# A change to a kernel

A Trainium2 kernel in raw Bass. Each change is traced through the code before it is run; then its result is given, and at the end why.

## The inputs

From the reference program:

~~~python
kernel_name = 'mk_gnn_ffn_d1_gnn_r16_3cc95a'
~~~

The reference program's inputs, by name, type and shape:

~~~text
x: float32 [625, 768]
src: int32 [10000]
dst: int32 [10000]
L0_gnn_W1: float32 [768, 768]
L0_gnn_b1: float32 [768]
L0_gnn_W2: float32 [768, 768]
L0_gnn_b2: float32 [768]
L0_ffn_ln1_g: float32 [768]
L0_ffn_ln1_b: float32 [768]
L0_ffn_ln2_g: float32 [768]
L0_ffn_ln2_b: float32 [768]
L0_ffn_Wq: float32 [12, 768, 64]
L0_ffn_Wk: float32 [12, 768, 64]
L0_ffn_Wv: float32 [12, 768, 64]
L0_ffn_Wp: float32 [768, 768]
L0_ffn_bp: float32 [768]
L0_ffn_Wg: float32 [768, 8]
L0_ffn_W1: float32 [8, 768, 3072]
L0_ffn_b1: float32 [8, 3072]
L0_ffn_W2: float32 [8, 3072, 768]
L0_ffn_b2: float32 [8, 768]
~~~

## The kernel

This version passes the check below. Parts that the changes do not touch are left out, as marked.

~~~python
from contextlib import ExitStack
import concourse.bass as bass
from concourse import mybir
F32 = mybir.dt.float32
F32R = mybir.dt.float32r
BF16 = mybir.dt.bfloat16
F16 = mybir.dt.float16
I32 = mybir.dt.int32
U32 = mybir.dt.uint32
ALU = mybir.AluOpType
ACT = mybir.ActivationFunctionType
AX = mybir.AxisListType.X
N, D = 625, 768
NE = 10000
H, HS = 12, 64
E, DF = 8, 3072
EPS = 1e-5
P = 125
C = N // P
HALF = 314
NP = 2 * HALF
DC = D // 128
HB = D // 2
PAIRS = H // 2
BIG = 4096
DECODE_BUSY, DEG_BUSY = 40, 10
EC = NE // P
EU = 4
GROUPS = [8, 8, EC // EU - 16]
RADIX = 4096
CAP = 128
K_OVER = N // CAP
TILES = E + K_OVER
CH = 3 * D
FCH = DF // (CH // DC)
FW = CH // DC
JW = FW // 128
SCH = 2 * FCH
AHEAD = 3
SLOTS = 4
RAWS = 4
GNN1, GNN2, WV, WQ, WK, WP = range(6)
FRONT = 12
PAIR_FRONT = {(0, 1): 8, (0, 3): 9, (1, 1): 10}
F_SLOTS, F_RAWS = 3, 2
F_SLOT = (0, 1, 2, 0, 1, 2, 0, 3, 1, 2, 0, 1)
E_SLOT = 2
def pairs(hi_lo_a, hi_lo_b):
    (ah, al), (bh, bl) = hi_lo_a, hi_lo_b
    return ((ah, bh), (ah, bl), (al, bh))
def build(nc, x, src, dst, gW1, gb1, gW2, gb2, ln1_g, ln1_b, ln2_g, ln2_b,
          Wq, Wk, Wv, Wp, bp, Wg, W1, b1, W2, b2, out):
    ctx = ExitStack()
    with ctx:
        def sb(name, shape, dt, stack=ctx):
            return stack.enter_context(nc.sbuf_tensor(name, shape, dt))
        def sem(name):
            return ctx.enter_context(nc.semaphore(name))
        def region(name, size, *variants):
            made = {}
            for variant in variants:
                with ExitStack() as s:
                    for n, shape, dt in variant:
                        made[n] = sb(n, shape, dt, s)
            sb(name, [128, size], F32)
            return made
        x1_d = nc.dram_tensor("x1_d", (N, D), F32, kind="Internal").ap()
        xf_d = nc.dram_tensor("xf_d", (N, D), F32, kind="Internal").ap()
        hs_d = nc.dram_tensor("hs_d", ((TILES + 1) * CAP, D), F32, kind="Internal").ap()
        ys_d = nc.dram_tensor("ys_d", ((TILES + 1) * CAP, D), F32, kind="Internal").ap()
# ... lines 71 to 73 left out
        before = sb("before", [P, P], BF16)
# ... lines 75 to 108 left out
        RB = 7680
# ... lines 110 to 143 left out
        S, ohs, ohd = R0["S"], R0["ohs"], R0["ohd"]
# ... lines 145 to 154 left out
        Sd = (R2["Sh"], R2["Sl"])
        k_ = (R2["kh"], R2["kl"])
        x2, base = R2["x2"], R2["base"]
        xs, tmp, b1r = R3["xs"], R3["tmp"], R3["b1r"]
# ... lines 159 to 163 left out
        ps = ctx.enter_context(nc.psum_tensor("ps", [128, 8, 512], F32))
        def two(b, rows_=128):
            return ps[0:rows_, b:b + 2, 0:HALF]
        def wide(b, rows_):
            return ps[0:rows_, b:b + 2, 0:HB]
        def halves(t):
            return t.rearrange("p (a b) -> p a b", a=2)
        def blocks(b, rows_, n, width=128):
            flat = ps[0:rows_, b:b + 2, :].rearrange("p a b -> p (a b)")
            return flat[:, 0:n * 128].rearrange("p (n w) -> p n w", w=128)[:, :, 0:width]
        def turned_parts(u):
            c, nb = u % C, min(u % C + 1, 4)
            parts = [(blocks(4 + u % 2, P, nb, P), 0, nb)]
            if c == 4:
                parts.append((ps[0:P, 6:7, 384:384 + P], 4, 1))
            return parts
        def score_banks(u):
            h, c = divmod(u, C)
            return (c + 2 * (h % 2)) % 4
        def score_rows(u):
            b = score_banks(u)
            if u % C < 4:
                return ps[0:P, b, :]
            return ps[0:P, b:b + 2, :].rearrange("p a b -> p (a b)")
        UNITS = H * C
# ... lines 189 to 196 left out
        s_var, s_root = sem("variances_made"), sem("roots_made")
        s_vec, s_act = sem("vector_steps"), sem("scalar_steps")
        s_ef, s_oh, s_ohused = sem("edge_columns"), sem("onehots_made"), sem("onehots_used")
        s_cint, s_cdec, s_cadd = sem("counts_read"), sem("counts_decoded"), sem("counts_added")
# ... lines 201 to 210 left out
        s_tr, s_trh, s_trl, s_pv, s_pvh, s_pvl = (sem(n) for n in (
            "probs_turned", "probs_hi", "probs_lo", "heads_done", "heads_hi", "heads_lo"))
        s_ptz = sem("probs_padded")
        s_wp, s_x2, s_base, s_n2, s_n2T, s_h2T, s_gate = (sem(n) for n in (
            "attn_projected", "x2_made", "base_made", "n2_made", "n2_turned", "h2T_made", "gates_done"))
# ... lines 216 to 232 left out
        def wview(t):
            return t[:, :].rearrange("p (c f) -> p c f", c=3)
        class Count:
            def __init__(self, eng, s):
                self.eng, self.s, self.n = eng, s, 0
            def __call__(self, ins):
                self.n += 1
                ins.then_inc(self.s, 1)
                self.eng.wait_ge(self.s, self.n)
        def split(n):
            return (s_flo0, n) if n <= F_SLOTS else (s_flo, n - F_SLOTS)
        USED = {GNN1: (s_xw, C), GNN2: (s_xw, 2 * C), WV: (s_pj, C), WQ: (s_pj, C + PAIRS),
                WK: (s_pj, C + 2 * PAIRS), WP: (s_wp, C)}
        def slot_free(n):
            earlier = [m for m in range(n) if F_SLOT[m] == F_SLOT[n]]
            return USED[earlier[-1] // 2] if earlier else (s_agg, 2 * DC) if n >= F_SLOTS else None
        def raw_value(n):
            total = 0
            for m in range(n % F_RAWS, n + 1, F_RAWS):
                total += 48 if m // 2 in (WQ, WK, WV) else 16
            return total
        FULL = [raw_value(FRONT - 2), raw_value(FRONT - 1), 0, 0]
        block = ctx.enter_context(nc.Block())
        @block.sync
        def _(sp):
# ... lines 258 to 267 left out
            for n in range(FRONT):
# ... lines 269 to 272 left out
                if m in (WQ, WK, WV):
                    for c in range(3):
                        sp.dma_start(wview(r)[:, c, :].rearrange("p (h s) -> p h s", h=H),
                                     head(mats[m])[3 * half + c]).then_inc(s_raw[n % F_RAWS], 16)
                else:
                    sp.dma_start(wview(r), mat(mats[m])[:, 3 * half:3 * half + 3, :]
# ... lines 279 to 308 left out
        def _(g):
            step = Count(g, s_pool)
            gp = nc.gpsimd
            gp.iota(iota16[:, :], pattern=[[1, 626]], base=0, channel_multiplier=0,
                    allow_small_or_imprecise_dtypes=True).then_inc(s_const, 1)
            step(gp.memset(ident[:, :], 0.0))
            gp.affine_select(out=ident[:, :], in_=ident[:, :], compare_op=ALU.not_equal, fill=1.0,
# ... lines 316 to 331 left out
            gp.iota(iota8[:, :], pattern=[[1, E]], base=0, channel_multiplier=0,
                    allow_small_or_imprecise_dtypes=True).then_inc(s_const, 1)
            gp.iota(capk[:, :], pattern=[[CAP, K_OVER]], base=CAP, channel_multiplier=0,
                    allow_small_or_imprecise_dtypes=True).then_inc(s_const, 1)
            def add_counts(gr):
                g.wait_ge(s_cdec, gr + 1)
                gp.tensor_tensor(S[:, :, 0:HALF], S[:, :, 0:HALF], clo[:, :, :], ALU.add)
                gp.tensor_tensor(S[:, :, HALF:NP], S[:, :, HALF:NP], chi[:, :, :], ALU.add).then_inc(s_cadd, 1)
# ... lines 340 to 359 left out
            g.dma_start(tok(xf_d), xf[:, :, :]).then_inc(s_xfst, 16)
            g.wait_ge(s_sc, UNITS)
            g.wait_ge(s_xfst, 16)
            g.wait_ge(s_x1st, 16)
# ... lines 364 to 372 left out
            for c in range(C):
                g.indirect_dma_start(out=hs_d[:, :], out_offset=bass.IndirectOffsetOnAxis(ap=slot[:, c:c + 1], axis=0),
                                     in_=n2[:, c, :], in_offset=None).then_inc(s_scat, 16)
            g.wait_ge(s_scat, 16 * C)
            g.dma_start(hs[0:CAP, :], hs_d[0:CAP, :]).then_inc(s_hs, 16)
            g.wait_ge(s_base, C)
            for c in range(C):
                g.indirect_dma_start(out=x2[:, c, :], out_offset=None, in_=b2[:, :],
                                     in_offset=bass.IndirectOffsetOnAxis(ap=eidx[:, c:c + 1], axis=0)
                                     ).then_inc(s_b2g, 16)
            def tile(t):
                g.wait_ge(s_hgT, t + 1)
                g.dma_start(hs[0:CAP, :], hs_d[bass.ds((t + 1) * CAP, CAP), :]).then_inc(s_hs, 16)
                g.wait_ge(s_yev, 2 * t + 2)
                g.dma_start(ys_d[bass.ds(t * CAP, CAP), :], ysb[0:CAP, :]).then_inc(s_yst, 16)
# ... lines 388 to 398 left out
            for c in range(C):
                g.indirect_dma_start(out=x2[:, c, :], out_offset=None, in_=ys_d[:, :],
                                     in_offset=bass.IndirectOffsetOnAxis(ap=slot1[:, c:c + 1], axis=0)
                                     ).then_inc(s_yg, 16)
            g.wait_ge(s_yg, 16 * C)
        @block.scalar
        def _(a):
            act = nc.scalar
            def hi(out_, in_, s, func=ACT.Copy):
                act.activation(out_, in_, func).then_inc(s, 1)
            roots = [0]
            def root_of(n=1):
                roots[0] += 1
                a.wait_ge(s_var, roots[0])
                act.activation(root[:, 0:n], var[:, 0:n], ACT.Sqrt).then_inc(s_root, 1)
            def front(n):
                if n >= F_SLOTS:
                    a.wait_ge(*slot_free(n))
                a.wait_ge(s_raw[n % F_RAWS], raw_value(n))
                hi(front_w[F_SLOT[n]][0][:, :], raw[n % F_RAWS][:, :], s_fhi)
# ... lines 419 to 423 left out
            for g in range(len(GROUPS)):
# ... lines 425 to 428 left out
                if g == 0:
                    front(0)
                    a.wait_ge(s_misc, 1)
                    act.activation(lnT[:, :], ps[:, 6, 0:4 * DC], ACT.Copy).then_inc(s_miscev, 1)
                    act.activation(b1T[:, :], ps[:, 6, 128:320], ACT.Copy).then_inc(s_miscev, 1)
                if g == 1:
                    front(1)
            for c in range(C):
                a.wait_ge(s_S, C)
                act.activation(Sd[0][:, c, :], S[:, c, :], ACT.Copy).then_inc(s_Shi, 1)
            root_of(C)
            root_of(C)
            for c in range(C):
                a.wait_ge(s_ln0, c + 1)
                hi(xn[0][:, c, :], tmp[:, c % 2, :], s_xnh)
            front(2)
            def agg(r):
                for m in range(DC):
                    a.wait_ge(s_agg, r * DC + m + 1)
                    if not r and not m:
                        a.wait_ge(s_Slo, C)
                        a.wait_ge(s_zero, 16 * (TILES + 1 + K_OVER))
                    hi(halves(ag[0][:, m, :]), two(2 * (m % 2)), s_aggh)
            agg(0)
            for c in range(C):
                a.wait_ge(s_t, c + 1)
                hi(xn[0][:, c, :], tmp[:, c % 2, :], s_hh)
            front(3)
            front(4)
            agg(1)
            def h_turned(c):
                a.wait_ge(s_n1T, c + 1)
                if c >= 2:
                    a.wait_ge(s_hTl, c - 1)
                for m in range(DC):
                    act.activation(aff[c % 2][:, m, :], blocks(2 * (c % 2), 128, DC, P)[:, m, :], ACT.Identity,
                                   scale=lnT[:, m:m + 1], bias=lnT[:, DC + m:DC + m + 1]).then_inc(s_aff, 1)
                a.wait_ge(s_aff, DC * (c + 1))
                hi(hT[0][:, :, c * P:(c + 1) * P], aff[c % 2][:, :, :], s_hTh)
            def v_out(c):
                a.wait_ge(s_pj, c + 1)
                if not c:
                    a.wait_ge(s_x1st, 16)
                hi(v[0][:, c, :].rearrange("p (a b) -> p a b", a=2), wide(4 + 2 * (c % 2), P), s_pjh)
            for i in range(C + 1):
                root_of(2)
                if i >= 3:
                    h_turned(i - 3)
                if i == 4:
                    front(5)
            h_turned(3)
            v_out(0)
            h_turned(4)
            v_out(1)
            front(6)
            v_out(2)
            front(7)
            v_out(3)
            v_out(4)
            def pair_out(r, m):
                a.wait_ge(s_pj, C + r * PAIRS + m + 1)
                if not r and not m:
                    a.wait_ge(s_xfst, 16)
                hi(halves((q, k_)[r][0][:, m, :]), two(2 * (m % 2)), s_pjh)
            for r in range(2):
                for m in range(PAIRS):
                    pair_out(r, m)
                    if (r, m) in PAIR_FRONT:
                        front(PAIR_FRONT[r, m])
            front(11)
            def split_hi(n, t):
                if isinstance(t, int) and n < SLOTS:
                    a.wait_ge(*USED[WK if n == 0 else WP])
                else:
                    a.wait_ge(s_used, SCH * t + n + 1 - SLOTS)
                a.wait_ge(s_raw[n % RAWS], (SCH // RAWS * 16) * t + FULL[n % RAWS] + 16 * (n // RAWS + 1))
                hi(whi[n % SLOTS][:, :], raw[n % RAWS][:, :], s_mhi)
            def turned(u):
                h, c = divmod(u, C)
                a.wait_ge(s_tr, u + 1)
                if u == 0:
                    a.wait_ge(s_ptz, 1)
                elif c == 0 and h or c == 2 and h:
                    a.wait_ge(s_pv, 2 * h - 1 + c // 2)
                for place, b0, nb in turned_parts(u):
                    ins = act.activation(pT[0][:, b0:b0 + nb, c * P:(c + 1) * P], place, ACT.Copy)
                ins.then_inc(s_trh, 1)
            def head_out(h):
                r0 = 64 * (h % 2)
                a.wait_ge(s_pv, 2 * h + 2)
                hi(halves(q[0][r0:r0 + 64, h // 2, :]), ps[r0:r0 + 64, 6:8, 0:HALF], s_pvh)
            for i in range(UNITS + 5):
                if 3 <= i < UNITS + 3:
                    turned(i - 3)
                if i < UNITS:
                    c = i % C
                    n = (c + 1) * P + (c + 1) % 2
# ... lines 526 to 528 left out
                    act.activation(pr[:, i % 3, 0:n], score_rows(i)[:, 0:n], ACT.Exp, bias=negmax[:, i % 2, :],
                                   scale=float(D) ** -0.5, accum_out=ssum[:, i % 2, :]).then_inc(s_ex, 1)
                if i >= 9 and (i - 9) % C == 0:
                    head_out((i - 9) // C)
            split_hi(0, 0)
            def h2_turned(c):
                a.wait_ge(s_n2T, c + 1)
                for m in range(DC):
                    act.activation(h2T[:, m, c * P:(c + 1) * P], blocks(0, 128, DC, P)[:, m, :], ACT.Identity,
                                   scale=lnT[:, 2 * DC + m:2 * DC + m + 1],
                                   bias=lnT[:, 3 * DC + m:3 * DC + m + 1]).then_inc(s_h2T, 1)
            for c in range(C):
                if c == C - 1:
                    split_hi(1, 0)
                root_of()
                if c >= 1:
                    h2_turned(c - 1)
# ... lines 546 to 549 left out
            def tile_in(n_in, n_a):
                a.wait_ge(s_hgT, n_in)
                for m in range(DC):
                    act.activation(hgf[:, m, :], blocks(6, 128, DC, CAP)[:, m, :], ACT.Identity,
                                   scale=lnT[:, 2 * DC + m:2 * DC + m + 1],
                                   bias=lnT[:, 3 * DC + m:3 * DC + m + 1]).then_inc(s_hga, 1)
                a.wait_ge(s_hga, n_a)
                hi(hg[0][:, :, :], hgf[:, :, :], s_hgh)
            tile_in(1, DC)
            def tile(t, first):
                for k in range(SCH):
                    if k == 0:
                        for n in range(3 if first else 0, 3):
                            split_hi(n, t)
                        if not first:
                            a.wait_ge(s_used, SCH * t)
                            a.wait_ge(s_yst, 16 * t)
# ... lines 567 to 578 left out
                    if k == FCH + 2:
                        tile_in(t + 2, DC * t + 2 * DC)
            tile(0, True)
            with a.Fori(1, E) as t:
                tile(t, False)
# ... lines 584 to 592 left out
        def _(d):
            dve = nc.vector
            step = Count(d, s_vec)
            def lo(out_, in_, hi_, s, relu=False):
                if relu:
                    dve.scalar_tensor_tensor(out_, in_, 0.0, hi_, ALU.max, ALU.subtract).then_inc(s, 1)
                else:
                    dve.tensor_tensor(out_, in_, hi_, ALU.subtract).then_inc(s, 1)
            def front(n):
                d.wait_ge(s_fhi, n + 1)
                w_hi, w_lo = front_w[F_SLOT[n]]
                lo(w_lo[:, :], raw[n % F_RAWS][:, :], w_hi[:, :], s_flo)
            def rsqrt(in_, by, op, out_, n):
                rsqrts[0] += 1
                dve.tensor_scalar(var[:, 0:n], in_, by, None, op).then_inc(s_var, 1)
                d.wait_ge(s_root, rsqrts[0])
                step(dve.reciprocal(root[:, 0:n], root[:, 0:n]))
                step(dve.tensor_tensor(newt[:, 0:n], root[:, 0:n], root[:, 0:n], ALU.mult))
                step(dve.tensor_tensor(newt[:, 0:n], newt[:, 0:n], var[:, 0:n], ALU.mult))
                step(dve.tensor_scalar(newt[:, 0:n], newt[:, 0:n], -0.5, 1.5, ALU.mult, ALU.add))
                step(dve.tensor_tensor(out_, newt[:, 0:n], root[:, 0:n], ALU.mult))
            rsqrts = [0]
            def norm(out_, in_):
                dve.bn_stats(stats[:, 0, 0, :], in_[:, 0:HB])
                step(dve.bn_stats(stats[:, 0, 1, :], in_[:, HB:D]))
                step(dve.bn_aggr(mv[:, :], stats[:, 0, :, :]))
                rsqrt(mv[:, 1:2], EPS, ALU.add, rstd[:, :], 1)
                return dve.tensor_scalar(out_, in_, mv[:, 0:1], rstd[:, :], ALU.subtract, ALU.mult)
# ... lines 621 to 624 left out
            step(dve.tensor_copy(ef[:, 0:2, :], ei[:, :, :]))
            step(dve.tensor_scalar(ef[:, 2, :], ef[:, 1, :], float(HALF), None, ALU.is_ge))
            step(dve.scalar_tensor_tensor(ef[:, 3, :], ef[:, 2, :], -float(HALF), ef[:, 1, :], ALU.mult, ALU.add))
            step(dve.tensor_scalar(ef[:, 2, :], ef[:, 2, :], float(RADIX - 1), 1.0, ALU.mult, ALU.add))
            def onehots(i, first):
                for j in range(EU):
                    at = bass.ds(i * EU + j, 1)
                    if not first:
                        d.wait_ge(s_ohused, EU * i + j - (EU - 1))
                    dve.tensor_scalar(ohs[:, j, :], iota16[:, :], ef[:, 0, at], None, ALU.is_equal)
                    dve.tensor_scalar(ohd[:, j, :], iota16[:, 0:HALF], ef[:, 3, at], ef[:, 2, at],
                                      ALU.is_equal, ALU.mult).then_inc(s_oh, 1)
            def decode(g):
                d.wait_ge(s_cint, g + 1)
                if g:
                    d.wait_ge(s_cadd, g)
                dve.tensor_scalar(clo[:, :, :], cint[:, :, :], RADIX - 1, None, ALU.bitwise_and)
                dve.tensor_scalar(chi[:, :, :], cint[:, :, :], 12, None, ALU.logical_shift_right).then_inc(s_cdec, 1)
            d.wait_ge(s_const, 9)
            dve.tensor_copy(onesr[:, :], onesb[:, 0:2]).then_inc(s_busy, 1)
            at = 0
            for g, steps in enumerate(GROUPS):
                if g == 0:
                    onehots(0, True)
                    with d.Fori(1, steps) as i:
                        onehots(i, False)
                else:
                    with d.Fori(at, at + steps) as i:
                        onehots(i, False)
# ... lines 654 to 674 left out
            deg = ps[0:P, 5, 0:2 * C].rearrange("p (c o) -> p c o", o=2)[:, :, 0]
            dve.tensor_scalar(dtmp[:, 0, :], deg, 0.0, None, ALU.is_gt)
            rsqrt(deg, 1.0, ALU.max, dtmp[:, 1, :], C)
            step(dve.tensor_tensor(dinv[:, :], dtmp[:, 0, :], dtmp[:, 1, :], ALU.mult))
            dve.tensor_tensor(rx[:, 1, :], rx[:, 0, :], dinv[:, :], ALU.mult).then_inc(s_dinv, 1)
            step(dve.reduce_max(mv[:, 0:1], deg, AX))
            dve.tensor_scalar(big[:, 0:1], mv[:, 0:1], float(BIG), None, ALU.is_ge).then_inc(s_big, 1)
            d.wait_ge(s_dinv, 1)
            for c in range(C + 1):
# ... lines 684 to 694 left out
            def agg(r):
                for m in range(DC):
                    d.wait_ge(s_aggh, r * DC + m + 1)
                    lo(halves(ag[1][:, m, :]), two(2 * (m % 2)), halves(ag[0][:, m, :]), s_aggl)
            agg(0)
            d.wait_ge(s_bc, 32)
            for c in range(C):
# ... lines 702 to 707 left out
                d.wait_ge(s_tb, c + 1)
                dve.tensor_scalar(tmp[:, c % 2, :], tmp[:, c % 2, :], 0.0, dinv[:, c:c + 1], ALU.max, ALU.mult
                                  ).then_inc(s_t, 1)
                d.wait_ge(s_hh, c + 1)
                lo(xn[1][:, c, :], tmp[:, c % 2, :], xn[0][:, c, :], s_hl)
            front(3)
            front(4)
            agg(1)
            d.wait_ge(s_xb, C)
            def h_turned(c):
                rows_ = slice(c * P, (c + 1) * P)
                d.wait_ge(s_hTh, c + 1)
                lo(hT[1][:, :, rows_], aff[c % 2][:, :, :], hT[0][:, :, rows_], s_hTl)
            def v_out(c):
                d.wait_ge(s_pjh, c + 1)
                lo(v[1][:, c, :].rearrange("p (a b) -> p a b", a=2), wide(4 + 2 * (c % 2), P),
                   v[0][:, c, :].rearrange("p (a b) -> p a b", a=2), s_pjl)
            for i in range(C + 1):
                if i < C:
                    d.wait_ge(s_xw, C + i + 1)
                    dve.scalar_tensor_tensor(xs[:, i, :].rearrange("p (a b) -> p a b", a=2), wide(4 + 2 * (i % 2), P),
                                             dinv[:, i:i + 1], xs[:, i, :].rearrange("p (a b) -> p a b", a=2),
                                             ALU.mult, ALU.add).then_inc(s_x1, 1)
                norms = [(1, xf[:, i - 1, :], n1[:, i - 1, :], s_n1)] if i else []
                norms += [(0, xs[:, i, :], xf[:, i, :], s_xf)] if i < C else []
                for k, in_, _, _ in norms:
                    if k == 0:
                        d.wait_ge(s_x1, i + 1)
                    elif i:
                        d.wait_ge(s_xf, i)
                    for half in range(2):
                        ins = dve.bn_stats(stats[:, k, half, :], in_[:, half * HB:(half + 1) * HB])
                step(ins)
                for k, _, _, _ in norms:
                    ins = dve.bn_aggr(mvx[:, k, :], stats[:, k, :, :])
                step(ins)
                k0, k1 = min(n[0] for n in norms), max(n[0] for n in norms) + 1
                rsqrt(mvx[:, k0:k1, 1], EPS, ALU.add, rx[:, 0, k0:k1], k1 - k0)
                d.wait_ge(s_vec, step.n)
                for k, in_, out_, s_ in norms:
                    dve.tensor_scalar(out_, in_, mvx[:, k, 0:1], rx[:, 0, k:k + 1], ALU.subtract, ALU.mult
                                      ).then_inc(s_, 1)
                if i >= 3:
                    h_turned(i - 3)
                if i == 4:
                    front(5)
            h_turned(3)
            v_out(0)
            h_turned(4)
            for i in range(2):
                dve.memset(hT[i][:, :, N:NP].bitcast(F32), 0.0).then_inc(s_pad, 1)
            v_out(1)
            front(6)
            v_out(2)
            front(7)
            v_out(3)
            v_out(4)
            def pair_out(r, m):
                d.wait_ge(s_pjh, C + r * PAIRS + m + 1)
                lo(halves((q, k_)[r][1][:, m, :]), two(2 * (m % 2)), halves((q, k_)[r][0][:, m, :]), s_pjl)
            for r in range(2):
                for m in range(PAIRS):
                    pair_out(r, m)
                    if (r, m) in PAIR_FRONT:
                        front(PAIR_FRONT[r, m])
            front(11)
            d.wait_ge(s_pj, 2 * PAIRS + C)
            for i in range(2):
                for b in range(1, C, 2):
                    dve.memset(pT[i][:, b, b * P - 1:b * P].bitcast(F32), 0.0)
                last = dve.memset(pT[i][:, :, N:NP].bitcast(F32), 0.0)
            last.then_inc(s_ptz, 1)
            def turned(u):
                c = u % C
                d.wait_ge(s_trh, u + 1)
                cols = slice(c * P, (c + 1) * P)
                for place, b0, nb in turned_parts(u):
                    ins = dve.tensor_tensor(pT[1][:, b0:b0 + nb, cols], place,
                                            pT[0][:, b0:b0 + nb, cols], ALU.subtract)
                ins.then_inc(s_trl, 1)
            def head_out(h):
                r0 = 64 * (h % 2)
                d.wait_ge(s_pvh, h + 1)
                lo(halves(q[1][r0:r0 + 64, h // 2, :]), ps[r0:r0 + 64, 6:8, 0:HALF],
                   halves(q[0][r0:r0 + 64, h // 2, :]), s_pvl)
            for i in range(UNITS + 5):
                if i < UNITS:
                    c = i % C
                    n = (c + 1) * P + (c + 1) % 2
                    d.wait_ge(s_sc, i + 1)
                    dve.reduce_max(smax[:, i % 2, :], score_rows(i)[:, 0:n], AX).then_inc(s_rmx, 1)
                if 1 <= i <= UNITS:
                    d.wait_ge(s_ex, i)
                    dve.reciprocal(rsum[:, i % 2, :], ssum[:, (i - 1) % 2, :]).then_inc(s_rs, 1)
                if i < UNITS:
                    d.wait_ge(s_rmx, i + 1)
                    dve.tensor_scalar(negmax[:, i % 2, :], smax[:, i % 2, :], -(float(D) ** -0.5), None,
                                      ALU.mult).then_inc(s_mx, 1)
                if 3 <= i < UNITS + 3:
                    turned(i - 3)
                if 1 <= i <= UNITS:
                    d.wait_ge(s_rs, i)
                    n = ((i - 1) % C + 1) * P
                    dve.tensor_scalar(pr[:, (i - 1) % 3, 0:n], pr[:, (i - 1) % 3, 0:n], rsum[:, i % 2, :], None,
                                      ALU.mult).then_inc(s_nm, 1)
                if i >= 9 and (i - 9) % C == 0:
                    head_out((i - 9) // C)
            d.wait_ge(s_pv, 2 * H)
            def split_lo(n, t):
                d.wait_ge(s_mhi, SCH * t + n + 1)
                lo(wlo[n % SLOTS][:, :], raw[n % RAWS][:, :], whi[n % SLOTS][:, :], s_mlo)
            d.wait_ge(s_xfld, 16)
            split_lo(0, 0)
            for c in range(C):
                d.wait_ge(s_wp, c + 1)
                dve.tensor_tensor(x2[:, c, :].rearrange("p (a b) -> p a b", a=2), wide(4 + 2 * (c % 2), P),
                                  x2[:, c, :].rearrange("p (a b) -> p a b", a=2), ALU.add).then_inc(s_x2, 1)
# ... lines 825 to 843 left out
            for c in range(C):
                last = dve.tensor_scalar(ohe[:, c, :], iota8[:, :], ef5[:, c:c + 1], None, ALU.is_equal)
            step(last)
            ohb = rt[:, 4, 0:C * E // 2].bitcast(BF16).rearrange("p (c e) -> p c e", e=E)
# ... lines 848 to 877 left out
            step(dve.reduce_sum(ovend, tp[:, :, :], AX))
            dve.tensor_scalar(sl, qt, 0.0, None, ALU.is_gt)
            step(dve.tensor_tensor(ovb, ovend, nov, ALU.subtract))
            step(dve.tensor_tensor(prod, ohe, ovb.rearrange("p (o e) -> p o e", o=1).broadcast_to((P, C, E)), ALU.mult))
# ... lines 882 to 888 left out
            dve.tensor_copy(slot[:, :], sl).then_inc(s_slot, 1)
            dve.tensor_scalar(slot1[:, :], sl, float(CAP), None, ALU.add)
            dve.tensor_copy(over[0:1, 0:1], ovend[0:1, E - 1:E])
            step(dve.tensor_tensor(ok, ovend[0:1, :].rearrange("p (o e) -> p o e", o=1).broadcast_to((1, K_OVER, E)),
                                   iota8[0:1, 0:K_OVER].rearrange("p (s o) -> p s o", o=1).broadcast_to((1, K_OVER, E)),
                                   ALU.is_le))
            step(dve.reduce_sum(rt[0:1, 6, 32:32 + K_OVER], ok, AX))
            step(dve.tensor_scalar(rt[0:1, 6, 32:32 + K_OVER], rt[0:1, 6, 32:32 + K_OVER], float(E - 1), None, ALU.min))
            dve.tensor_copy(over[0:1, 1:1 + K_OVER], rt[0:1, 6, 32:32 + K_OVER]).then_inc(s_route, 1)
            def tile_in(n_h):
                d.wait_ge(s_hgh, n_h)
                lo(hg[1][:, :, :], hgf[:, :, :], hg[0][:, :, :], s_hgl)
# ... lines 901 to 906 left out
            def tile(e, t, first):
                for k in range(SCH):
                    if k == 0:
                        for n in range(2 if first else 0, 2):
                            split_lo(n, t)
                        if not first:
                            d.wait_ge(s_used, SCH * t)
                            d.wait_ge(s_yst, 16 * t)
                        dve.tensor_copy(ysb[0:CAP, HB:D], ps[0:CAP, 5, 0:HB]).then_inc(s_yev, 1)
                    if 2 <= k <= FCH + 1:
                        d.wait_ge(s_hidT, FCH * t + k - 1)
                        bcol = b1T[:, bass.ds(e * (DF // 128) + JW * (k - 2), JW)]
                        dve.tensor_tensor(bia[:, k % 2, :, :], blocks(2 + k % 2, 128, JW, CAP),
                                          bcol.rearrange("p (j o) -> p j o", o=1).broadcast_to((128, JW, CAP)),
                                          ALU.add).then_inc(s_bia, 1)
                    if k + 2 < SCH and not (first and k == 0):
                        split_lo(k + 2, t)
                    if 2 <= k <= FCH + 1:
                        d.wait_ge(s_hTh2, FCH * t + k - 1)
                        lo(hTT[1][:, JW * (k - 2):JW * (k - 1), :], bia[:, k % 2, :, :],
                           hTT[0][:, JW * (k - 2):JW * (k - 1), :], s_hTl2, relu=True)
                    if k == FCH + 2:
                        tile_in(t + 2)
            tile(0, 0, True)
            with d.Fori(1, E) as t:
                tile(t, t, False)
# ... lines 933 to 941 left out
            for c in range(C):
                d.wait_ge(s_yg, 16 * C)
                dve.scalar_tensor_tensor(x2[:, c, :], x2[:, c, :], wtok[:, c:c + 1], base[:, c, :],
                                         ALU.mult, ALU.add).then_inc(s_fin, 1)
        @block.tensor
        def _(pe):
            mm = nc.tensor.matmul
            def wpart(n, c):
                return [wview(t)[:, c % 3, :] for t in front_w[F_SLOT[n + c // 3]]]
            def count(i, first, last):
                for j in range(EU):
                    pe.wait_ge(s_oh, EU * i + j + 1)
                    for m in range(C):
                        ins = mm(ps[0:P, m, 0:HALF], ohs[:, j, m * P:(m + 1) * P], ohd[:, j, :],
                                 start=first and j == 0, stop=last and j == EU - 1)
                    ins.then_inc(s_ohused, 1)
            at = 0
            for g, steps in enumerate(GROUPS):
                if g:
                    pe.wait_ge(s_cint, g)
                count(at, True, False)
                with pe.Fori(at + 1, at + steps - 1) as i:
                    count(i, False, False)
                count(at + steps - 1, False, True)
                at += steps
                if g == 0:
                    pe.wait_ge(s_const, 9)
                    pe.wait_ge(s_rows, 64)
                    pe.wait_ge(s_b1r, 32)
                    nc.tensor.transpose(ps[:, 6, 0:4 * DC], rows[:, :], ident[0:4 * DC, 0:4 * DC])
                    for i in range(2):
                        ins = nc.tensor.transpose(ps[:, 6, 128 + 96 * i:224 + 96 * i], b1r[:, i, :], ident[0:96, 0:96])
                    ins.then_inc(s_misc, 1)
            def keep_busy(n, left, right):
                for _ in range(n):
                    mm(ps[0:left.shape[-1], 7, 0:512], left, right, start=True, stop=True)
            keep_busy(DECODE_BUSY, onesb[:, :], ohs[:, 0, 0:512])
            pe.wait_ge(s_busy, 1)
            pe.wait_ge(s_Shi, C)
            pe.wait_ge(s_Slo, C)
            for c2 in range(C):
                for c in range(C):
                    for i, t in enumerate(Sd):
                        ins = mm(ps[0:P, 5, 2 * c2:2 * c2 + 2], t[:, c, c2 * P:(c2 + 1) * P], onesr[:, :],
                                 start=c == 0 and i == 0, stop=c == C - 1 and i == 1)
            ins.then_inc(s_deg, 1)
            keep_busy(DEG_BUSY, onesb[:, :], ohs[:, 0, 0:512])
            pe.wait_ge(s_big, 1)
            mm(ps[0:1, 4, 0:2], big[:, 0:1], onesb[:, 0:2], start=True, stop=True).then_inc(s_bigs, 1)
            keep_busy(DEG_BUSY, onesb[:, :], ohs[:, 0, 0:512])
            pe.wait_ge(s_bigi, 1)
            any_big = pe.value_load(bigi[0:1, 0:1], min_val=0, max_val=P)
            def aggregate(r, exact):
                for m in range(DC):
                    if r or m >= 2:
                        pe.wait_ge(s_aggl, r * DC + m - 1)
                    for half in range(2):
                        for c in range(C):
                            if not r and not m and not half:
                                pe.wait_ge(s_xnl, c + 1)
                            xp = [t[:, c, m * 128:(m + 1) * 128] for t in xn]
                            sp_ = [t[:, c, half * HALF:(half + 1) * HALF] for t in Sd]
                            products = pairs(sp_, xp)[0:2 if exact else 3]
                            for i, (rr, l) in enumerate(products):
                                ins = mm(ps[:, 2 * (m % 2) + half, 0:HALF], l, rr, start=c == 0 and i == 0,
                                         stop=c == C - 1 and i == len(products) - 1)
                    ins.then_inc(s_agg, 1)
            def aggregation(r):
                with pe.If(any_big > 0):
                    aggregate(r, False)
                with pe.If(any_big < 1):
                    aggregate(r, True)
            def rows_product(lhs, n, c, bank):
                for half in range(2):
                    for m in range(DC):
                        lp = [t[:, m, c * P:(c + 1) * P] for t in lhs]
                        wp = [t[:, half * HB:(half + 1) * HB] for t in wpart(n, m)]
                        for i, (l, rr) in enumerate(pairs(lp, wp)):
                            ins = mm(ps[0:P, bank + half, 0:HB], l, rr,
                                     start=m == 0 and i == 0, stop=m == DC - 1 and i == 2)
                return ins
            pe.wait_ge(s_miscev, 2)
            aggregation(0)
            pe.wait_ge(s_aggl, DC)
            pe.wait_ge(*split(2))
            for c in range(C):
                if c >= 2:
                    pe.wait_ge(s_t, c - 1)
                ins = rows_product(ag, 2 * GNN1, c, 4 + 2 * (c % 2))
                ins.then_inc(s_xw, 1)
            pe.wait_ge(s_hl, C)
            aggregation(1)
            pe.wait_ge(s_aggl, 2 * DC)
            pe.wait_ge(*split(4))
            def turn_n1(c):
                pe.wait_ge(s_n1, c + 1)
                if c >= 2:
                    pe.wait_ge(s_aff, DC * (c - 1))
                for m in range(DC):
                    ins = nc.tensor.transpose(blocks(2 * (c % 2), 128, DC, P)[:, m, :], n1[:, c, m * 128:(m + 1) * 128],
                                              ident[0:P, 0:P])
                ins.then_inc(s_n1T, 1)
            for c in range(C):
                pe.wait_ge(s_x1, c - 1) if c >= 2 else pe.wait_ge(s_t, C)
                rows_product(ag, 2 * GNN2, c, 4 + 2 * (c % 2)).then_inc(s_xw, 1)
                if c >= 2:
                    turn_n1(c - 2)
            pe.wait_ge(s_x1, C)
            pe.wait_ge(*split(2 * WV + 2))
            for c in range(C):
                pe.wait_ge(s_hTl, c + 1)
                if c >= 2:
                    pe.wait_ge(s_pjl, c - 1)
                rows_product(hT, 2 * WV, c, 4 + 2 * (c % 2)).then_inc(s_pj, 1)
                if c < 2:
                    turn_n1(c + 3)
            pe.wait_ge(s_pad, 2)
            for r, w in enumerate((WQ, WK)):
                pe.wait_ge(*split(2 * w + 2))
                for m in range(PAIRS):
                    if r or m >= 2:
                        pe.wait_ge(s_pjl, C + r * PAIRS + m - 1)
                    for half in range(2):
                        for c in range(DC):
                            wp = [t[:, m * 128:(m + 1) * 128] for t in wpart(2 * w, c)]
                            hp = [t[:, c, half * HALF:(half + 1) * HALF] for t in hT]
                            for i, (l, rr) in enumerate(pairs(wp, hp)):
                                ins = mm(ps[:, 2 * (m % 2) + half, 0:HALF], l, rr,
                                         start=c == 0 and i == 0, stop=c == DC - 1 and i == 2)
                    ins.then_inc(s_pj, 1)
            pe.wait_ge(s_pjl, 2 * PAIRS + C)
            def scores(u):
# ... lines 1074 to 1079 left out
                for a0, a1 in ((0, min(n, 512)), (512, n)):
                    if a1 <= a0:
                        continue
                    bank = b + a0 // 512
                    qp = [t[r0:r0 + 64, m, c * P:(c + 1) * P] for t in q]
                    kp = [t[r0:r0 + 64, m, a0:a1] for t in k_]
                    d0, d1 = max(c * P, a0), min(n, a1)
                    for i, (l, rr) in enumerate(pairs(qp, kp)):
                        ins = mm(ps[0:P, bank, 0:a1 - a0], l, rr, start=i == 0, stop=i == 2)
                        if i == 0 and d1 > d0:
                            mm(ps[0:P, bank, d0 - a0:d1 - a0], identb[0:P, 0:P], cmask[:, d0 - c * P:d1 - c * P],
                               start=False, stop=False)
                ins.then_inc(s_sc, 1)
            def turn(u):
                pe.wait_ge(s_nm, u + 1)
                if u >= 2:
                    pe.wait_ge(s_trl, u - 1)
                for place, b0, nb in turned_parts(u):
                    for b in range(nb):
                        ins = nc.tensor.transpose(place[:, b, :],
                                                  pr[:, u % 3, (b0 + b) * P:(b0 + b + 1) * P], ident[0:P, 0:P])
                ins.then_inc(s_tr, 1)
            def values(h, half):
                m = h // 2
                pe.wait_ge(s_trl, C * h + (C if half else 3))
                if h:
                    pe.wait_ge(s_pvl, h)
                parts = []
                for b in range(C):
                    t0 = max(b * P - b % 2, half * HALF)
                    t1 = (half + 1) * HALF
                    if t0 < t1:
                        vp = [t[:, b, m * 128:(m + 1) * 128] for t in v]
                        pp = [t[:, b, t0:t1] for t in pT]
                        parts += [(t0, l, rr) for l, rr in pairs(vp, pp)]
                parts = parts[0:2] + parts[3:] + parts[2:3]
                for i, (t0, l, rr) in enumerate(parts):
                    ins = mm(ps[:, 6 + half, t0 - half * HALF:HALF], l, rr, start=i == 0, stop=i == len(parts) - 1)
                ins.then_inc(s_pv, 1)
            scores(0)
            for i in range(UNITS + 4):
                if i + 1 < UNITS:
                    scores(i + 1)
                    if i < 4:
                        keep_busy(4, k_[0][:, 0, 0:128], k_[0][:, 0, 0:512])
                if i >= 6 and (i - 6) % C == 0:
                    values((i - 6) // C, 0)
                if 2 <= i < UNITS + 2:
                    turn(i - 2)
                if i >= 8 and (i - 8) % C == 0:
                    values((i - 8) // C, 1)
            pe.wait_ge(s_pvl, H)
            pe.wait_ge(*split(FRONT))
            def turn_n2(c):
                pe.wait_ge(s_n2, c + 1)
                if c:
                    pe.wait_ge(s_h2T, DC * c)
                for m in range(DC):
                    ins = nc.tensor.transpose(blocks(0, 128, DC, P)[:, m, :], n2[:, c, m * 128:(m + 1) * 128],
                                              ident[0:P, 0:P])
                ins.then_inc(s_n2T, 1)
            def gate_products(c):
                pe.wait_ge(s_h2T, DC * (c + 1))
                for m in range(DC):
                    ins = mm(ps[0:P, 2, c * E:(c + 1) * E], h2T[:, m, c * P:(c + 1) * P], wg[:, m, :],
                             start=m == 0, stop=m == DC - 1)
                return ins
            pe.wait_ge(s_wg, 16)
            for c in range(C):
                if c >= 2:
                    pe.wait_ge(s_x2, c - 1)
                rows_product(q, 2 * WP, c, 4 + 2 * (c % 2)).then_inc(s_wp, 1)
                if c >= 2:
                    gate_products(c - 2)
                if c >= 1:
                    turn_n2(c - 1)
            gate_products(C - 2)
            turn_n2(C - 1)
            gate_products(C - 1).then_inc(s_gate, 1)
            pe.wait_ge(s_oh8, 1)
            ohb = rt[:, 4, 0:C * E // 2].bitcast(BF16).rearrange("p (c e) -> p c e", e=E)
            for c in range(C):
                for b in range(c + 1):
                    mm(ps[0:P, 3, c * E:(c + 1) * E], before[:, :] if b == c else onesb[:, :], ohb[:, b, :],
                       start=b == 0, stop=b == c)
            for b in range(C):
                ins = mm(ps[0:P, 3, C * E:(C + 1) * E], onesb[:, :], ohb[:, b, :], start=b == 0, stop=b == C - 1)
            ins.then_inc(s_rank, 1)
            def tile_in(n_in, n_read):
                pe.wait_ge(s_hs, n_in)
                if n_read is not None:
                    pe.wait_ge(s_hgl, n_read)
                for m in range(DC):
                    ins = nc.tensor.transpose(blocks(6, 128, DC, CAP)[:, m, :], hs[0:CAP, m * 128:(m + 1) * 128],
                                              ident[0:CAP, 0:CAP])
                ins.then_inc(s_hgT, 1)
            pe.wait_ge(s_route, 1)
            tile_in(16, None)
            def tile(t):
                first = isinstance(t, int)
                pe.wait_ge(s_hgl, t + 1)
                def turn_hid(k):
                    pe.wait_ge(s_hidev, FCH * t + k + 1)
                    if not first or k >= 2:
                        pe.wait_ge(s_bia, FCH * t + k - 1)
                    for j in range(JW):
                        ins = nc.tensor.transpose(blocks(2 + k % 2, 128, JW, CAP)[:, j, :],
                                                  hid[0:CAP, k % 2, j * 128:(j + 1) * 128], ident[0:CAP, 0:CAP])
                    ins.then_inc(s_hidT, 1)
                for k in range(FCH):
                    pe.wait_ge(s_mlo, SCH * t + k + 1)
                    if not first or k >= 2:
                        pe.wait_ge(s_hidev, FCH * t + k - 1)
                    i = k % SLOTS
                    for m in range(DC):
                        wp = [w[i][:, m * FW:(m + 1) * FW] for w in (whi, wlo)]
                        lp = [g_[:, m, :] for g_ in hg]
                        for j, (l, rr) in enumerate(pairs(lp, wp)):
                            ins = mm(ps[0:CAP, k % 2, 0:FW], l, rr, start=m == 0 and j == 0, stop=m == DC - 1 and j == 2)
                    ins.then_inc(s_used, 1)
                    if k:
                        turn_hid(k - 1)
                pe.wait_ge(s_yev, 2 * t + 2)
                for k in range(FCH):
                    pe.wait_ge(s_mlo, SCH * t + FCH + k + 1)
                    pe.wait_ge(s_hTl2, FCH * t + k + 1)
                    i = (FCH + k) % SLOTS
                    for half in range(2):
                        for j in range(JW):
                            wp = [w_[:, j, half * HB:(half + 1) * HB] for w_ in (wview(whi[i]), wview(wlo[i]))]
                            lp = [h_[:, JW * k + j, :] for h_ in hTT]
                            for jj, (l, rr) in enumerate(pairs(lp, wp)):
                                ins = mm(ps[0:CAP, 4 + half, 0:HB], l, rr, start=k == 0 and j == 0 and jj == 0,
                                         stop=k == FCH - 1 and j == JW - 1 and jj == 2)
                    ins.then_inc(s_used, 1)
                    if k == 0:
# ... lines 1216 to 1225 left out
_INS = ["x", "src", "dst", "L0_gnn_W1", "L0_gnn_b1", "L0_gnn_W2", "L0_gnn_b2", "L0_ffn_ln1_g", "L0_ffn_ln1_b",
        "L0_ffn_ln2_g", "L0_ffn_ln2_b", "L0_ffn_Wq", "L0_ffn_Wk", "L0_ffn_Wv", "L0_ffn_Wp", "L0_ffn_bp",
        "L0_ffn_Wg", "L0_ffn_W1", "L0_ffn_b1", "L0_ffn_W2", "L0_ffn_b2"]
def kernel(**inputs):
# ... lines 1230 to 1235 left out
    for name in _INS:
        a = _np.ascontiguousarray(inputs[name])
        arrays[f"in_{name}"] = a
        args.append(nc.dram_tensor(f"in_{name}", a.shape, _mybir.dt.from_np(a.dtype), kind="ExternalInput").ap())
    out = nc.dram_tensor("out_x", (N, D), F32, kind="ExternalOutput").ap()
# ... lines 1241 to 1244 left out
~~~

## The check

Each version is built for the chip and then run in the instruction-level simulator with its race detector on. The run must end, and the outputs must be finite and agree with the reference within bounds. A version can fail by a data race, a semaphore race, a deadlock, NaN or inf, wrong values, a read of memory that it has not written, or a refusal by the build. The simulator fills memory that was never written with NaN and refuses most reads of bytes that still belong to an earlier tile.

## Change 1, to the kernel above

~~~diff
--- before.py
+++ after.py
@@ -23,7 +23,7 @@
 HB = D // 2
 PAIRS = H // 2
 BIG = 4096
-DECODE_BUSY, DEG_BUSY = 40, 10
+DECODE_BUSY, DEG_BUSY = 58, 10
 EC = NE // P
 EU = 4
 GROUPS = [8, 8, EC // EU - 16]
@@ -471,12 +471,11 @@
                     a.wait_ge(s_x1st, 16)
                 hi(v[0][:, c, :].rearrange("p (a b) -> p a b", a=2), wide(4 + 2 * (c % 2), P), s_pjh)
             for i in range(C + 1):
-                root_of(2)
-                if i >= 3:
-                    h_turned(i - 3)
                 if i == 4:
                     front(5)
-            h_turned(3)
+                root_of(2)
+                if i >= 2:
+                    h_turned(i - 2)
             v_out(0)
             h_turned(4)
             v_out(1)
@@ -738,19 +737,18 @@
                     for half in range(2):
                         ins = dve.bn_stats(stats[:, k, half, :], in_[:, half * HB:(half + 1) * HB])
                 step(ins)
+                if i == 4:
+                    front(5)
                 for k, _, _, _ in norms:
                     ins = dve.bn_aggr(mvx[:, k, :], stats[:, k, :, :])
                 step(ins)
                 k0, k1 = min(n[0] for n in norms), max(n[0] for n in norms) + 1
                 rsqrt(mvx[:, k0:k1, 1], EPS, ALU.add, rx[:, 0, k0:k1], k1 - k0)
-                d.wait_ge(s_vec, step.n)
                 for k, in_, out_, s_ in norms:
                     dve.tensor_scalar(out_, in_, mvx[:, k, 0:1], rx[:, 0, k:k + 1], ALU.subtract, ALU.mult
                                       ).then_inc(s_, 1)
                 if i >= 3:
                     h_turned(i - 3)
-                if i == 4:
-                    front(5)
             h_turned(3)
             v_out(0)
             h_turned(4)
@@ -972,9 +970,9 @@
                     for i in range(2):
                         ins = nc.tensor.transpose(ps[:, 6, 128 + 96 * i:224 + 96 * i], b1r[:, i, :], ident[0:96, 0:96])
                     ins.then_inc(s_misc, 1)
-            def keep_busy(n, left, right):
+            def keep_busy(n, left, right, bank=7):
                 for _ in range(n):
-                    mm(ps[0:left.shape[-1], 7, 0:512], left, right, start=True, stop=True)
+                    mm(ps[0:left.shape[-1], bank, 0:512], left, right, start=True, stop=True)
             keep_busy(DECODE_BUSY, onesb[:, :], ohs[:, 0, 0:512])
             pe.wait_ge(s_busy, 1)
             pe.wait_ge(s_Shi, C)
@@ -1011,9 +1009,11 @@
                     aggregate(r, False)
                 with pe.If(any_big < 1):
                     aggregate(r, True)
-            def rows_product(lhs, n, c, bank):
+            def rows_product(lhs, n, c, bank, last_ready=None):
                 for half in range(2):
                     for m in range(DC):
+                        if last_ready and not half and m == DC - 1:
+                            pe.wait_ge(*last_ready)
                         lp = [t[:, m, c * P:(c + 1) * P] for t in lhs]
                         wp = [t[:, half * HB:(half + 1) * HB] for t in wpart(n, m)]
                         for i, (l, rr) in enumerate(pairs(lp, wp)):
@@ -1124,11 +1124,14 @@
                         keep_busy(4, k_[0][:, 0, 0:128], k_[0][:, 0, 0:512])
                 if i >= 6 and (i - 6) % C == 0:
                     values((i - 6) // C, 0)
+                if i >= UNITS:
+                    keep_busy(3, v[0][:, 0, 0:128], v[0][:, 0, 0:512], 0)
                 if 2 <= i < UNITS + 2:
                     turn(i - 2)
                 if i >= 8 and (i - 8) % C == 0:
                     values((i - 8) // C, 1)
-            pe.wait_ge(s_pvl, H)
+            pe.wait_ge(s_pvl, H - 2)
+            pe.wait_ge(s_trl, UNITS)
             pe.wait_ge(*split(FRONT))
             def turn_n2(c):
                 pe.wait_ge(s_n2, c + 1)
@@ -1148,7 +1151,7 @@
             for c in range(C):
                 if c >= 2:
                     pe.wait_ge(s_x2, c - 1)
-                rows_product(q, 2 * WP, c, 4 + 2 * (c % 2)).then_inc(s_wp, 1)
+                rows_product(q, 2 * WP, c, 4 + 2 * (c % 2), None if c else (s_pvl, H)).then_inc(s_wp, 1)
                 if c >= 2:
                     gate_products(c - 2)
                 if c >= 1:
~~~

### Trace

1. Hunks in order.
 - `DECODE_BUSY` goes 40 to 58: more PE filler into PSUM bank 7, reading `onesb` and `ohs`.
 - Scalar loop: `front(5)` moves ahead of `root_of(2)` at i=4. `h_turned(i - 2)` replaces `h_turned(i - 3)`, and the separate `h_turned(3)` goes. Touched: `aff`, `hT[0]`, `front_w` slot 0, `s_fhi`, `s_hTh`.
 - Vector loop: `front(5)` moves between the bn_stats step and bn_aggr; `d.wait_ge(s_vec, step.n)` is removed.
 - `keep_busy` gains `bank=7`.
 - `rows_product` gains `last_ready`.
 - Scores loop: for i>=60, three fillers read `v[0]` and write bank 0. `s_pvl` H becomes H-2, and a wait on `s_trl` UNITS is added.
 - The WP product for c=0 gets `(s_pvl, H)`.

2. `DECODE_BUSY`. Could 18 more matmuls overtake a writer of `ohs`? The `DEG_BUSY` calls, issued later on the PE, read the same `ohs[:, 0, 0:512]`, so those bytes must already stay put past the longer burst. Bank 7 is the same bank, and each matmul has `start=True`. Only time is added.

3. Scalar `h_turned` one trip earlier: can ACT stall before a root that its producer needs?
 - i=2: `root_of(2)`, then `h_turned(0)` waits `s_n1T` 1. The PE issues `turn_n1(0)` after its GNN2 product c=2, which waits `s_x1` 1; `turn_n1(0)` itself waits `s_n1` 1. DVE trip 1 makes n1[0]. None of these needs ACT's later roots.
 - i=3: `h_turned(1)` waits `s_n1T` 2. `turn_n1(1)` follows product c=3 (`s_x1` 2) and needs `s_n1` 2, from DVE trip 2. ACT already served root trip 2.
 - i=4: `h_turned(2)` waits `s_n1T` 3 and `s_hTl` 1. `turn_n1(2)` needs `s_n1` 3 (DVE trip 3) and `s_aff` 6 (`h_turned(0)`). `s_hTl` 1 comes at the end of DVE trip 3, which needs only `s_hTh` 1.
 - i=5: `h_turned(3)` waits `s_n1T` 4 and `s_hTl` 2. `turn_n1(3)` sits after the WV product c=0, which needs `s_hTl` 1 and `split(6)`, that is `s_flo` 3, meaning `front(5)` finished on DVE. That happens in DVE trip 4. `s_n1` 4 also comes from trip 4, and `s_hTl` 2 from `h_turned(1)` there.
 The chain has no cycle. The following order `v_out(0)`, `h_turned(4)` is unchanged.

4. Does the early `h_turned` overwrite `aff` or `hT`? `aff[c % 2]` is reused at c>=2 under `a.wait_ge(s_hTl, c - 1)`, which follows the DVE read of c-2. PSUM blocks at banks 0/1 and 2/3 are rewritten by `turn_n1(c)` only after `s_aff` DC*(c-1). The layout lines that could alias `hT` are left out. The printed waits still put `h_turned(0)` after PE product c=2, hence after all of aggregation 1.

5. `front(5)` placement. F_SLOT[5]=0; earlier uses are 0 and 3, so `slot_free(5)` is USED[1] = (`s_xw`, 10). Does ACT waiting for `s_xw` 10 ahead of root trip 4 deadlock? The tenth increment is PE product c=4, waiting `s_x1` 3 (DVE trip 2); the intervening `turn_n1(1)` needs `s_n1` 2. Root trip 4 is not in that path. DVE trip 4 itself begins with `s_xw` C+5 = 10, then its `front(5)` waits `s_fhi` 6, which ACT posts before its root. DVE and ACT agree on the order: front, then root. ACT's preceding item is `h_turned(1)`, without an `s_hTl` wait. The weight slot's last PE reader is product c=4, finished at `s_xw` 10, so neither `w_hi` nor `w_lo` is overwritten early. The refill of `raw` is in lines left out; the order of fronts, and so of `s_flo`, stays 3, 4, 5, 6.

6. The removed `d.wait_ge(s_vec, step.n)`. The Trainium skill, on VectorE, warns that DRAIN does not make a same-engine read-after-write safe. Is `rx` then read unwaited? The last line of `rsqrt` is `step(dve.tensor_tensor(out_, ...))`, and `Count.__call__` ends with `self.eng.wait_ge(self.s, self.n)`. No step comes between, so the removed wait repeated the value already waited for. `mvx` is covered by `step(ins)` after bn_aggr, also earlier. The `front(5)` subtraction between touches neither `stats` nor `mvx`.

7. Fillers into bank 0 for i=60..63. The skill's PSUM page says two engines in one bank and quadrant at once collide. Who may still read bank 0?
 - `score_banks`: for h=11, (c+2)%4. Unit 57 (c=2) uses bank 0, 58 bank 1, 59 (c=4) banks 2 and 3. Unit 54 (h=10, c=4) used banks 0 and 1.
 - The readers of unit 57 are `reduce_max` and Exp. At PE i=59, `turn(57)` waits `s_nm` 58. DVE posts that after `s_rs` 58, itself after `s_ex` 58, so Exp 57 is complete; its bias depended on `reduce_max` 57. The fillers at i=60 come later.
 - Units 58 and 59 read banks 1, 2, 3; transposes sit in 4, 5, 6; values in 6, 7. Bank 0 is free.
 - The next bank 0 writer is `turn_n2`, also PE, in order.

8. Operands of the fillers: could `v[0]` carry unwritten rows? `v_out` copies `wide(..., P)` into `v[0][:, c, :]`, so the tile matches 125 rows and every one is written. Left is [125,128] and right [125,512] of 768 columns; the output is `ps[0:128, 0, 0:512]`, one full bank. `v` was complete at `s_pjl` 2*PAIRS+C, and `values(11, 1)` still reads it at i=63 after the last filler, so nothing may have replaced it.

9. The relaxed wait before WP. Product c=0 writes banks 4 and 5. Their last readers are `turned(58)` (bank 4) and `turned(59)` (bank 5, plus 6). `s_trl` 60 follows the DVE read of 59, which waited on `s_trh` 60, so ACT is out too.
 `q[t][:, m, ...]` for m=0..4 holds heads 0..9, ready at `s_pvl` 10. m=5 holds heads 10 and 11, and `if last_ready and not half and m == DC - 1` waits `s_pvl` 12 before m=5. Half 1 comes after that wait. DVE writes only `q[..., 5, :]` meanwhile, a disjoint range.
 Banks 6 and 7 are first written by c=1, after `s_pvl` 12, so `head_out(11)` is over.

10. Can `s_pvl` 12 be met while the PE is inside the product? `values(11, 1)` was issued at i=63 and posts `s_pv` 24; ACT and DVE do `head_out(11)` at i=64, (64-9)%5=0, inside `range(65)`. No wait there needs the WP product. The other calls of `rows_product` leave `last_ready` as None.

11. Weighing: no fault was found. The riskiest new access is the bank 0 filler against Exp 57, closed by `pe.wait_ge(s_nm, u + 1)` in `turn(57)`. Next is the early WP product, closed by `s_trl` UNITS and the m=5 wait. What remains is aliasing in layout lines left out. The forecast is a pass.

Verdict before the run: it passes the check (chance of passing: 88 in 100).

### Result

The version passed the check.

## Why change 1 passed

A near version failed with a data race:

~~~text
RaceCondition: Single-core race (core 0)
READ(kh) without proper synchronization with prior op WRITE(x2) that updates xf_back to 16, but this READ only waited on xf_back >= 0. The prior op is SDMA packets on SWDGE queue 0 (qPoolDynamic) engines 10,11,12,13,14 (#5 on engine 0).
Prior Instruction I-500 :  PL DMACopy wait:S[x1_stored]>=16 out=[dt.float32@x2_set:[[3840, 125], [768, 5], [1, 768]]] in=[dt.float32@xf_d_set:[[768, 125], [96000, 5], [1, 768]]] queue=qPoolDynamic mode=Copy oob_is_err=True cce_op=AluOpType.bypass single_packet=False ant_dge_precooked=False  update:S[xf_back]+=16
[cut]
~~~

From that version to this one:

~~~diff
--- before.py
+++ after.py
@@ -1126,5 +1126,5 @@
                     values((i - 6) // C, 0)
                 if i >= UNITS:
-                    keep_busy(3, k_[0][:, 0, 0:128], k_[0][:, 0, 0:512], 0)
+                    keep_busy(3, v[0][:, 0, 0:128], v[0][:, 0, 0:512], 0)
                 if 2 <= i < UNITS + 2:
                     turn(i - 2)
~~~

The easiest place to break was the operand of the fillers at `if i >= UNITS:`. The Pool queue waits `g.wait_ge(s_sc, UNITS)`, `g.wait_ge(s_xfst, 16)` and `g.wait_ge(s_x1st, 16)`, and the near version's message shows I-500 then copying `xf_d` into `x2`. `x2` and `k_` both come from `R2`; the message reports them as conflicting memory. Once `scores(59)` has completed, that copy may run while the PE is at i=60 to 63.

The near version's fillers read `k_[0]` there, so READ(kh) met WRITE(x2) with no wait on `xf_back`. The passing line, `keep_busy(3, v[0][:, 0, 0:128], v[0][:, 0, 0:512], 0)`, moves both operands off `kh`; it is the only line that differs. `v` still serves `values(11, 1)` at i=63, after the last filler. The older `k_[0]` fillers run at `i < 4`, long before `s_sc` reaches 60.

Bank 0 is safe because `turn(57)` waits `s_nm` 58, which follows Exp 57.

The rule comes from the message and the code: a semaphore that releases a buffer covers only the reads issued before its increment.

On a chip. No chip run of this version is shown, and a pass in the simulator leaves that open.

The trace in hindsight. The forecast was right. Step 8 decided it, with step 7 for the bank. Step 8 never asks who reuses operand memory after `s_sc` 60, and its argument covers the tile rather than the bytes: `values(11, 1)` reads columns 640 to 767, the fillers 0 to 511. Where `v` lies is left out; the pass settles that doubt for the simulator only.

Step 5 is false at "F_SLOT[5]=0; earlier uses are 0 and 3": `F_SLOT[5]` is 2 and the one earlier use is 2. `USED[2 // 2]` still gives `s_xw` 10, so its order holds. Step 1 repeats the error in "`front_w` slot 0"; it is slot 2. Steps 4 and 5 noted left-out layout and refill lines.

To carry over. When filler matmuls are added after the last real reader of a buffer, check which semaphore releases that buffer's memory to its next tenant, and pick operands whose memory is not yet released.
